# Sparse spike-driven MoE FFN: gate normalisation and capacity positions rearranged around the deferred gating step

A Trainium2 kernel in Tile, reviewed for correctness before it was run.

## The reference

~~~python
import numpy as np
import jax
import jax.numpy as jnp
def _softmax(x, axis=-1):
    return jax.nn.softmax(x, axis=axis)
def _gelu(x):
    return jax.nn.gelu(x, approximate=True)
def _silu(x):
    return jax.nn.silu(x)
def _sigmoid(x):
    return jax.nn.sigmoid(x)
def _layernorm(x, axis=-1, eps=1e-05):
    m = jnp.mean(x, axis=axis, keepdims=True)
    v = jnp.var(x, axis=axis, keepdims=True)
    return (x - m) / jnp.sqrt(v + eps)
def _scatter_add(tgt, idx, src, axis=0):
    return tgt.at[idx].add(src)
def _segment_sum(src, seg, n):
    return jax.ops.segment_sum(src, seg, n)
kernel_name = 'mk_adaln_ffn_d1_seqx_r4_637a3e'
def setup_inputs(seed: int=0):
    np.random.seed(seed)
    _w = jnp.asarray
    def _rec_inputs():
        import jax
        import jax.numpy as jnp
        _rk = jax.random.key(seed)
        x = -0.000125 + 0.9999 * jax.random.normal(jax.random.fold_in(_rk, 1), (32, 64, 256), jnp.float32)
        _lenS = 64 - jax.random.randint(jax.random.fold_in(_rk, 7), (32,), 0, max(1, 64 // 4) + 1, jnp.int32)
        _lenS2 = 64 - jax.random.randint(jax.random.fold_in(_rk, 8), (32,), 0, max(1, 64 // 4) + 1, jnp.int32)
        cond_1024 = jax.random.uniform(jax.random.fold_in(_rk, 11), (32, 256), jnp.float32, 0.0, 0.999927)
        return (x, cond_1024)
    x, cond_1024 = _rec_inputs()
    def _L0_cond_setup():
        import jax, jax.numpy as jnp
        import numpy as np
        DT = 0.001
        key = jax.random.key(seed)
        k1, k2 = jax.random.split(key)
        inputs = jax.random.normal(k1, (16, 512, 256), dtype=jnp.float32)
        initial_state = jax.random.uniform(k2, (16, 256), dtype=jnp.float32)
        return {'inputs': inputs, 'initial_state': initial_state}
    _L0_cond_all = _L0_cond_setup()
    _L0_cond_in = {k: v for k, v in _L0_cond_all.items() if k in ()}
    del _L0_cond_all
    def _L0_ffn_setup():
        import jax, jax.numpy as jnp
        import numpy as np
        HID, FFN, E, K = (256, 1024, 8, 2)
        CAP_FACTOR = 1.25
        key = jax.random.key(seed)
        k1, k2, k3, k4 = jax.random.split(key, 4)
        B, T = (4, 512)
        x = jax.random.normal(k1, (B, T, HID), dtype=jnp.float32)
        router_w = jax.random.normal(k2, (E, HID), dtype=jnp.float32) * 0.02
        w1 = jax.random.normal(k3, (E, HID, FFN), dtype=jnp.float32) * 0.02
        w2 = jax.random.normal(k4, (E, FFN, HID), dtype=jnp.float32) * 0.02
        return {'x': x, 'router_w': router_w, 'w1': w1, 'w2': w2}
    _L0_ffn_all = _L0_ffn_setup()
    _L0_ffn_in = {k: v for k, v in _L0_ffn_all.items() if k in ('router_w', 'w1', 'w2')}
    del _L0_ffn_all
    return {'x': x, 'cond_1024': cond_1024, 'L0_ffn_router_w': _L0_ffn_in['router_w'], 'L0_ffn_w1': _L0_ffn_in['w1'], 'L0_ffn_w2': _L0_ffn_in['w2']}
def reference(x, cond_1024, L0_ffn_router_w, L0_ffn_w1, L0_ffn_w2):
    import jax
    import jax.numpy as jnp
    def _L0_cond_ref(inputs, initial_state):
        import jax, jax.numpy as jnp
        import numpy as np
        DT = 0.001
        rates = jax.nn.relu(inputs) * DT
        c = initial_state[:, None, :] + jnp.cumsum(rates, axis=1)
        fl = jnp.floor(c)
        prev = jnp.concatenate([jnp.floor(initial_state)[:, None, :], fl[:, :-1, :]], axis=1)
        spikes = fl - prev
        return spikes / DT
    def _L0_ffn_ref(x, router_w, w1, w2):
        import jax, jax.numpy as jnp
        import numpy as np
        HID, FFN, E, K = (256, 1024, 8, 2)
        CAP_FACTOR = 1.25
        B, T, H = x.shape
        N = B * T
        x_flat = x.reshape(N, H)
        C = max(1, int(CAP_FACTOR * N / E * K))
        logits = x_flat @ router_w.T
        probs = jax.nn.softmax(logits, axis=-1)
        top_v, top_i = jax.lax.top_k(probs, K)
        top_v = top_v / jnp.sum(top_v, axis=-1, keepdims=True)
        out = jnp.zeros_like(x_flat)
        for k in range(K):
            eid = top_i[:, k]
            gate = top_v[:, k]
            onehot = jax.nn.one_hot(eid, E, dtype=jnp.int32)
            pos = jnp.take_along_axis(jnp.cumsum(onehot, axis=0), eid[:, None], axis=1)[:, 0] - 1
            keep = pos < C
            slot = jnp.where(keep, eid * C + pos, E * C)
            buf = jnp.zeros((E * C + 1, H), dtype=x.dtype).at[slot].add(x_flat * keep[:, None].astype(x.dtype))
            expert_in = buf[:E * C].reshape(E, C, H)
            h = jax.nn.gelu(jnp.einsum('ech,ehf->ecf', expert_in, w1), approximate=False)
            y = jnp.einsum('ecf,efh->ech', h, w2)
            tok = y.reshape(E * C, H)[jnp.minimum(slot, E * C - 1)]
            out = out + tok * (gate * keep.astype(x.dtype))[:, None]
        return out.reshape(B, T, H)
    x = x + _L0_ffn_ref(_L0_cond_ref(x, cond_1024), L0_ffn_router_w, L0_ffn_w1, L0_ffn_w2)
    return x
_drawn_inputs = setup_inputs
def setup_inputs(seed=0):
    import zlib
    import numpy as np
    out = dict(_drawn_inputs(seed))
    spreads = {}
    factors = {}
    for name, (base, spread) in spreads.items():
        noise = np.random.default_rng([zlib.crc32(name.encode()), seed]).standard_normal(out[name].shape)
        drawn = base * np.exp(spread * noise) if base else spread * noise
        out[name] = jnp.asarray(drawn.astype(out[name].dtype))
    for name, factor in factors.items():
        out[name] = (out[name] * factor).astype(out[name].dtype)
    return out
~~~

## The kernel before

This version read memory that it had not written, or went out of bounds:

~~~text
RuntimeError: Attempt to read data for sbuf tensor g0_344 (id: 91) accessed memory that's uninitialized
~~~

Parts that the change does not touch are left out, as marked.

~~~python
from contextlib import ExitStack
import concourse.bass as bass
import concourse.tile as tile
from concourse import mybir
from concourse._compat import with_exitstack
from concourse.ap import dram_disjoint_views
from concourse.masks import make_identity, make_upper_triangular
F32 = mybir.dt.float32
BF16 = mybir.dt.bfloat16
I32 = mybir.dt.int32
U32 = mybir.dt.uint32
AF = mybir.ActivationFunctionType
ALU = mybir.AluOpType
AX = mybir.AxisListType
PSUM = bass.MemoryType.PSUM
DT = 0.001
INV_DT = 999.99995
TINY = 2.0**-126
CAP_FACTOR = 1.25
def tiles_at_most(N, E, K):
    return (K * N + E * 127) // 128
@with_exitstack
# ... lines 23 to 31 left out
):
    nc = tc.nc
    P = 128
    B, T, H = x.shape
    E, _, FF = w1.shape
    N = B * T
    NB = N // P
    HC = H // P
    FC = FF // P
    WE = HC * FF
    assert WE == FC * H
    of = out.rearrange("b t h -> (b t) h")
    const = ctx.enter_context(tc.tile_pool(name="const", bufs=1))
    wpool = ctx.enter_context(tc.tile_pool(name="weights", bufs=1))
    dram = ctx.enter_context(tc.tile_pool(name="dram", bufs=1, space=bass.MemoryType.DRAM))
    cond_sb = const.tile([B, H], F32, name="cond_sb")
    nc.scalar.dma_start(cond_sb, cond)
    x_sb = const.tile([P, NB, H], F32, name="x_sb")
# ... lines 50 to 52 left out
    rw_sb = const.tile([E, H], F32, name="rw_sb")
    nc.scalar.dma_start(rw_sb, router_w)
    w2_sb = wpool.tile([P, E * WE], F32, name="w2_sb")
# ... lines 56 to 65 left out
    spk_dram = dram.tile([N, H], F32, name="spk_dram")
    y_dram = dram.tile([tiles_at_most(N, E, 2) * P, H], F32, name="y_dram")
    shape = (B, T, H, E, FF)
    bad_i = const.tile([P, 1], I32, name="bad_i")
# ... lines 70 to 78 left out
SB = 32
RE = 32
@with_exitstack
def sparse(ctx, tc, xf, x_sb, cond_sb, rw_sb, w1r, w2_sb, out, bad_i, shape):
    nc = tc.nc
    P = 128
    B, T, H, E, FF = shape
    K = 2
    N = B * T
    NB = N // P
    HC = H // P
    FC = FF // P
    WE = HC * FF
    CAP = max(1, int(CAP_FACTOR * N / E * K))
    JT = NB * SB // P
    BT = NB // JT
    W = 2
    JW = JT // W
    BW = NB // W
    D = P // RE
    Q = E // D
    FAR = 4096.0
    assert E * H <= FAR
    FEW = 2.0**100
    UP = 128.0
    TOP = 512.0
    sc = ctx.enter_context(tc.tile_pool(name="sc", bufs=1))
# ... lines 106 to 110 left out
    warm = sc.tile([P, 4], F32, name="warm")
    nc.vector.memset(warm, 0.0)
    nc.scalar.activation(warm, warm, AF.Sqrt)
    zero = sc.tile([P, 1], F32, name="zero")
    nc.vector.memset(zero, 0.0)
    busy = sc.tile([P, 512], BF16, name="busy")
    nc.vector.memset(busy, 0.0)
    selc = sc.tile([3 * B, B], BF16, name="selc")
    selt = sc.tile([3 * B, B, T], BF16, name="selt")
# ... lines 120 to 140 left out
    trib = sc.tile([P, P], F32, name="trib")
# ... lines 142 to 147 left out
    hid = sc.tile([P, HC], I32, name="hid")
    nc.gpsimd.iota(hid, pattern=[[P, HC]], base=0, channel_multiplier=1)
    hsq = sc.tile([P, HC], I32, name="hsq")
    hlo = sc.tile([P, HC], I32, name="hlo")
    hhi = sc.tile([P, HC], I32, name="hhi")
    nc.gpsimd.tensor_tensor(hsq, hid, hid, ALU.mult)
    C = E + 2
    rwc = sc.tile([P, HC, 3, C + 2], BF16, name="rwc")
    dm = sc.tile([P, P], BF16, name="dm")
# ... lines 157 to 161 left out
    tri = sc.tile([P, P], BF16, name="tri")
    make_upper_triangular(nc, tri)
    tri_up = sc.tile([P, P], BF16, name="tri_up")
    tri_next = sc.tile([P, P], BF16, name="tri_next")
# ... lines 166 to 173 left out
    iota_s = sc.tile([P, SB, BT], BF16, name="iota_s")
    iota(iota_s, [[1, SB], [0, BT]], base=1 + int(UP))
    ident = sc.tile([P, P], F32, name="ident")
    make_identity(nc, ident)
    turn_r = sc.tile([P, SB, BT], F32, name="turn_r")
    iota(turn_r, [[1, SB], [SB, BT]])
    block_r = sc.tile([1, SB, BT], F32, name="block_r")
    iota(block_r, [[0, SB], [1, BT]])
    one = sc.tile([1, 1], F32, name="one")
# ... lines 183 to 186 left out
    bias = sc.tile([P, C], BF16, name="bias")
    nc.gpsimd.memset(bias, 0.0)
    nc.gpsimd.memset(bias[0:1, E : E + 2], FEW)
    ones = sc.tile([P, P], BF16, name="ones")
    nc.gpsimd.memset(ones, 1.0)
    turn = sc.tile([P, 2], F32, name="turn")
    trs = sc.tile([P, P], BF16, name="trs")
    top = sc.tile([P, P], BF16, name="top")
    nc.gpsimd.memset(top, 0.0)
    diagonal(top, 0, TOP)
    iota_r = sc.tile([P, RE, JW], F32, name="iota_r")
    iota(iota_r, [[1, RE], [0, JW]], base=1 + int(TOP))
    info = sc.tile([P, JT, 4], BF16, name="info")
    nc.gpsimd.memset(info[:, :, 2], 1.0)
    w1_row = sc.tile([P, Q, 2], F32, name="w1_row")
    for d in range(D):
        iota(w1_row[d * RE : (d + 1) * RE], [[D * H, Q], [int(FAR), 2]], base=d * H)
    rwt = sc.tile([P, HC, E], F32, name="rwt")
    rtmp = sc.tile([P, HC, E], F32, name="rtmp")
# ... lines 206 to 213 left out
    gp = ctx.enter_context(tc.tile_pool(name="gp", bufs=1))
    w1g = gp.tile([P, W, Q, 2, FF], F32, name="w1g")
    def clear(w, q):
        nc.scalar.copy(w1g[:, w, q, 1, :], zero[:, 0:1].to_broadcast([P, FF]))
    big = ctx.enter_context(tc.tile_pool(name="big", bufs=1))
    work = ctx.enter_context(tc.tile_pool(name="work", bufs=6))
    fw = ctx.enter_context(tc.tile_pool(name="fw", bufs=2))
    psum = ctx.enter_context(tc.tile_pool(name="psum", bufs=1, space=PSUM))
    wide = [psum.tile([P, 512], F32, name=f"wide{i}") for i in range(4)]
    mid = [psum.tile([P, 512], F32, name=f"mid{i}") for i in range(2)]
    small = [psum.tile([P, 512], F32, name=f"small{w}") for w in range(W)]
# ... lines 225 to 234 left out
    con = big.tile([3 * B, H], BF16, name="con")
    ctmp = big.tile([B, H], F32, name="ctmp")
    ge = big.tile([P, NB, H], BF16, name="ge")
    sums = big.tile([P, NB], BF16, name="sums")
# ... lines 239 to 242 left out
    def steps(i, n=1):
        rel = work.tile([P, n, H], F32, name=f"rel{n}")
# ... lines 245 to 261 left out
    sel = big.tile([P, JT, SB, BT], BF16, name="sel")
    nxt = big.tile([P, JT, SB, BT], BF16, name="nxt")
    seld = big.tile([P, JT, SB, BT], BF16, name="seld")
    spt = big.tile([P, JT, HC, P], BF16, name="spt")
    best = big.tile([P, JT, 8], F32, name="best")
    oh = big.tile([P, W, E, JW], BF16, name="oh")
    valid = big.tile([P, JT], BF16, name="valid")
    sq = big.tile([P, JT], F32, name="sq")
    root = big.tile([P, JT], F32, name="root")
    gap = big.tile([P, JT], F32, name="gap")
    rk_w, lg_w, tok_w = [None] * W, [None] * W, [None] * W
    NH = 3
    cum = [None] * NH
    hit = [big.tile([P, Q, D, RE, JW], BF16, name=f"hit{n}") for n in range(NH)]
    more = big.tile([P, E, JW], BF16, name="more")
    most = big.tile([P, JW], F32, name="most")
    over = big.tile([P, JW], BF16, name="over")
    far = big.tile([P, W, Q], F32, name="far")
    idx = [
        [[big.tile([P, 1], U32, name=f"idx{w}{q}{k}") for k in range(2)] for q in range(Q)] for w in range(W)
# ... lines 282 to 294 left out
    def chain(w, between):
# ... lines 296 to 299 left out
        live = big.tile([P, BW], BF16, name=f"live{w}")
# ... lines 301 to 370 left out
            tell(flat, trs, src.rearrange("p e j -> p (e j)"), start=True, stop=False)
            tell(flat, top, src.rearrange("p e j -> p (e j)"), start=False, stop=False)
            for i, (of, j) in enumerate(before):
                last = i == len(before) - 1
                if n == 2 and of is more:
                    tell(
                        cum[n], ones, of[:, :, j : j + 1].to_broadcast([P, E, JW]), start=False, stop=last
                    )
                else:
                    tell(cum[n][:, :, 1], ones, of[:, :, j], start=False, stop=last)
        nc.vector.tensor_tensor(root[:, js], pv[:, :, 1], sq[:, js], ALU.subtract)
        nc.scalar.activation(root[:, js], root[:, js], AF.Relu)
        nc.scalar.activation(root[:, js], root[:, js], AF.Sqrt, scale=0.25)
        between("places")
        nc.vector.tensor_scalar(info[:, js, 3], ps[:, :, E], -2.0 * FEW, None, ALU.is_le)
        strike(members[w][-1], 0)
        nc.vector.scalar_tensor_tensor(info[:, js, 0], s1, 0.5, root[:, js], ALU.mult, ALU.add)
        if w:
            strike(members[w][0], 0)
        nc.vector.tensor_tensor(info[:, js, 1], s1, info[:, js, 0], ALU.subtract)
        ri = few(mid[1], Q * 4).rearrange("p (q c) -> p q c", c=4)
        want = [(n, j) for n in members[w] for j in range(JW)]
        for q in range(Q):
            for s in (slice(0, 1), slice(1, 4)):
                for n, j in want:
                    tell(
                        ri[:, q, s],
                        slots_to_rows(n, q, j),
                        info[:, tiles(n)[j], s],
                        start=(n, j) == want[0],
                        stop=(n, j) == want[-1],
                    )
            if q + 1 < Q:
                for n in reversed(members[w]):
                    strike(n, q + 1)
            nc.vector.tensor_scalar(
                idx[w][q][0], ri[:, q, 0:1], w1_row[:, q, 0:1], E * H - 1.0, ALU.add, ALU.min
            )
            nc.vector.tensor_tensor(far[:, w, q : q + 1], ri[:, q, 1:2], w1_row[:, q, 1:2], ALU.add)
            nc.vector.scalar_tensor_tensor(
                idx[w][q][1], ri[:, q, 3:4], -FAR, far[:, w, q : q + 1], ALU.mult, ALU.add
            )
            for k in range(2):
                nc.gpsimd.indirect_dma_start(
                    out=w1g[:, w, q, k, :],
                    out_offset=None,
                    in_=w1r,
                    in_offset=bass.IndirectOffsetOnAxis(ap=idx[w][q][k], axis=0),
                    bounds_check=E * H - 1,
                    oob_is_err=False,
                )
            between(f"rows{q}")
    place = sc.tile([P, 1], BF16, name="place")
    iota(place, [[1, 1]], channel_multiplier=1)
    blk_j = sc.tile([P, JT], F32, name="blk_j")
    iota(blk_j, [[BT, JT]])
    iota_p = sc.tile([P, P], BF16, name="iota_p")
    iota(iota_p, [[1, P]], base=1)
    iota_o = sc.tile([P, P], F32, name="iota_o")
    iota(iota_o, [[1, P]], base=1)
    own = sc.tile([P, D], F32, name="own")
    nc.gpsimd.memset(own, 0.0)
    for d in range(D):
        nc.gpsimd.memset(own[d * RE : (d + 1) * RE, d : d + 1], 1.0)
    what = sc.tile([P, JT, 3], BF16, name="what")
    nc.gpsimd.memset(what[:, :, 2], 1.0)
    xlim = sc.tile([P, 1], F32, name="xlim")
    nc.gpsimd.memset(xlim, -0.9 / (T * DT))
    flag = sc.tile([P, 10], BF16, name="flag")
    nc.gpsimd.memset(flag, 0.0)
    blk = sc.tile([P, JT], F32, name="blk")
    tok1 = sc.tile([P, JT], F32, name="tok1")
    spin(6)
    pieces(nc.vector, [con[c * B : (c + 1) * B, :] for c in range(3)], cond_sb, ctmp)
    for i, n in ((0, 1), (1, 1), (2, 1), (3, 1), (4, 1), (5, 1), (6, 1), (7, 1)):
        steps(i, n)
    for i in range(3):
        summed_up(i)
    for i in range(3):
        begun(i)
        floor(i)
    for i in range(3, BW):
        summed_up(i)
        begun(i)
        floor(i)
        if i == 3:
            nc.vector.tensor_scalar(hhi, hsq, 8, 9, ALU.logical_shift_right, ALU.logical_shift_left)
            nc.vector.tensor_scalar(hlo, hsq, 255, 1, ALU.bitwise_and, ALU.logical_shift_left)
        if i == 5:
            nc.vector.tensor_copy(rwc[:, :, 0, C + 1], hhi)
            nc.vector.tensor_copy(rwc[:, :, 1, C + 1], hlo)
    clear(0, 0)
    tp = few(small[1], HC * E).rearrange("p (c e) -> p c e", e=E)
    for c in range(HC):
        nc.tensor.transpose(tp[:, c, :], rw_sb[:, c * P : (c + 1) * P], ident[:E, :E])
    steps(8, 2)
    nc.scalar.activation(rwt, tp, AF.Copy, scale=INV_DT)
    steps(10, 2)
    pieces(nc.gpsimd, [rwc[:, :, c, :E] for c in range(3)], rwt, rtmp)
    def second_states(at):
        if at == "live":
            summed_up(8)
        if at == "ranks":
            tb = few(small[1], 2)
            tell(tb[:, 0:1], turn_r[0:1].rearrange("p s q -> p (s q)"), one, start=True, stop=True)
            tell(tb[:, 1:2], block_r.rearrange("p s q -> p (s q)"), one, start=True, stop=True)
            nc.scalar.copy(turn, tb)
            nc.gpsimd.tensor_scalar(trs, turn_r.rearrange("p s q -> p (s q)"), turn[:, 0:1], None, ALU.is_ge)
            nc.gpsimd.tensor_scalar(blk, blk_j, turn[:, 1:2], None, ALU.add)
            nc.gpsimd.tensor_copy(what[:, :, 1], blk)
            nc.gpsimd.tensor_scalar(tok1, blk, float(P), 1.0, ALU.mult, ALU.add)
            for i in (12, 14):
                steps(i, 2)
            begun(8)
            summed_up(9)
            begun(9)
        if at == "spikes":
            floor(8)
            summed_up(10)
            begun(10)
        if at == "logits":
            summed_up(11)
            begun(11)
        if at == "places":
            summed_up(12)
            begun(12)
        if at == "rows0":
            floor(9)
        if at == "rows1":
            for i in range(10, NB):
                floor(i)
                if i + 3 < NB:
                    summed_up(i + 3)
                    begun(i + 3)
    g0 = big.tile([P, JT], F32, name="g0")
    g1 = big.tile([P, JT], F32, name="g1")
    ohk = big.tile([P, K, JT, E], BF16, name="ohk")
    ohj = [oh[:, w].rearrange("p e j -> p j e") for w in range(W)]
    def choices(w):
        js = slice(w * JW, (w + 1) * JW)
        nc.vector.tensor_tensor(gap[:, js], best[:, js, 1], best[:, js, 0], ALU.subtract)
        nc.vector.tensor_scalar(valid[:, js], lg_w[w][:, :, E], 0.0, None, ALU.is_lt)
        nc.vector.tensor_tensor(ohk[:, 0, js], lg_w[w][:, :, :E], bc(best[:, js, 0], E), ALU.is_equal)
        nc.vector.tensor_tensor(ohk[:, 0, js], ohk[:, 0, js], ohj[w], ALU.mult)
        nc.vector.tensor_tensor(ohk[:, 1, js], ohj[w], ohk[:, 0, js], ALU.subtract)
    def others(at):
        if at == "live":
            nc.vector.tensor_reduce(most, cum[0].rearrange("p e j -> p j e"), AX.X, ALU.max)
            nc.vector.tensor_scalar(over, most, TOP + RE, None, ALU.is_gt)
            nc.vector.tensor_tensor(more, oh[:, 0], over.unsqueeze(1).to_broadcast([P, E, JW]), ALU.mult)
        if at in ("ranks", "spikes", "logits", "places"):
            spin(1, 256)
        if at == "spikes":
            choices(0)
    chain(0, second_states)
    clear(0, 1)
    clear(1, 0)
    clear(1, 1)
    chain(1, others)
    nc.scalar.activation(warm, zero[:, 0:1].to_broadcast([P, 4]), AF.Exp)
    spin(2)
    for w in range(W):
        tok_w[w] = few(small[w], JW)
        for j in range(JW):
            tell(
                tok_w[w][:, j : j + 1],
                sel[:, w * JW + j].rearrange("p s q -> p (s q)"),
                place,
                start=True,
                stop=True,
            )
    spin(2)
    choices(1)
    nc.scalar.activation(g1, gap, AF.Exp)
    nc.scalar.activation(warm, zero[:, 0:1].to_broadcast([P, 4]), AF.Gelu)
    cc = big.tile([P, K, JT], BF16, name="cc")
    for k in range(K):
        nc.vector.tensor_tensor(cc[:, k, :], ohk[:, k, :, k], valid, ALU.subtract)
    member = [big.tile([P, JW], BF16, name="member0"), big.tile([P, JT], BF16, name="member1")]
    spot = [big.tile([P, JW], BF16, name="spot0"), big.tile([P, JT], BF16, name="spot1")]
    nc.vector.tensor_tensor(member[0], valid[:, :JW], over, ALU.subtract)
    nc.vector.tensor_copy(member[1][:, :JW], over)
    nc.vector.tensor_copy(member[1][:, JW:], valid[:, JW:])
    cp = few(small[0], K * JT).rearrange("p (k j) -> p k j", k=K)
    tell(cp.rearrange("p k j -> p (k j)"), trs, cc.rearrange("p k j -> p (k j)"), start=True, stop=False)
    for j in range(JT - 1):
        tell(cp[:, :, j + 1 :], ones, bc(cc[:, :, j], JT - 1 - j), start=False, stop=j == JT - 2)
    at = [None] * W
    for w in range(W):
        n = (w + 1) * JW
        at[w] = few(small[w], n)
        tell(at[w], tri, member[w], start=True, stop=False)
        for j in range(n - 1):
            tell(
                at[w][:, j + 1 :],
                ones,
                member[w][:, j : j + 1].to_broadcast([P, n - 1 - j]),
                start=False,
                stop=j == n - 2,
            )
    spin(4)
    pos = big.tile([P, K, JT], F32, name="pos")
    nc.vector.tensor_tensor(pos, cp, tok1.unsqueeze(1).to_broadcast([P, K, JT]), ALU.add)
    nc.vector.tensor_tensor(g1, g1, g0, ALU.mult)
    g = big.tile([P, K, JT, E], F32, name="g")
    gsum = big.tile([P, JT, E], F32, name="gsum")
    gpc = big.tile([P, JT, E, 3], BF16, name="gpc")
    def gated():
        for w in range(W):
            nc.vector.tensor_tensor(spot[w], at[w], member[w], ALU.mult)
            js = slice(w * JW, (w + 1) * JW)
            nc.vector.tensor_copy(what[:, js, 0], tok_w[w])
        nc.vector.tensor_scalar(g0, g1, 1.0, None, ALU.add)
        nc.vector.tensor_tensor(tok1, tok1, what[:, :, 0], ALU.add)
        nc.vector.reciprocal(g0, g0)
        nc.vector.tensor_tensor(pos, cp, tok1.unsqueeze(1).to_broadcast([P, K, JT]), ALU.add)
        nc.vector.tensor_tensor(g1, g1, g0, ALU.mult)
        for k, gk in enumerate((g0, g1)):
            nc.vector.tensor_tensor(g[:, k], ohk[:, k], bc(gk, E), ALU.mult)
        for k in range(K):
            nc.vector.scalar_tensor_tensor(
                g[:, k, :, k], pos[:, k, :], float(CAP), g[:, k, :, k], ALU.is_le, ALU.mult
            )
        nc.vector.tensor_tensor(gsum, g[:, 0], g[:, 1], ALU.add)
        pieces(nc.vector, [gpc[:, :, :, c] for c in range(3)], gsum, g[:, 0])
    gate = big.tile([P, W, Q], F32, name="gate")
    back = big.tile([P, W, Q, P], F32, name="back")
    gr_w, ro_w = [None] * W, [None] * W
    def returns(w):
        gr = few(small[w], Q * D * 3).rearrange("p (q d c) -> p q d c", d=D, c=3)
        ro = few(small[w], Q)
        gr_w[w], ro_w[w] = gr, ro
        want = [(n, j) for n in members[w] for j in range(JW)]
        for q in range(Q):
            for n, j in want:
                tell(
                    gr[:, q].rearrange("p d c -> p (d c)"),
                    slots_to_rows(n, q, j),
                    gpc[:, tiles(n)[j], q * D : (q + 1) * D, :].rearrange("p d c -> p (d c)"),
                    start=(n, j) == want[0],
                    stop=(n, j) == want[-1],
                )
            for n, j in want:
                t = tiles(n)[j]
                tell(
                    ro[:, q : q + 1],
                    slots_to_rows(n, q, j),
                    spot[w][:, t : t + 1],
                    start=(n, j) == want[0],
                    stop=(n, j) == want[-1],
                )
    def returned(w):
        gd = big.tile([P, Q, D], F32, name=f"gd{w}")
        nc.vector.tensor_reduce(gd, gr_w[w], AX.X, ALU.add)
        ros = big.tile([P, Q], F32, name=f"ros{w}")
        nc.vector.tensor_copy(ros, ro_w[w])
        nc.vector.tensor_tensor(gd, gd, own.unsqueeze(1).to_broadcast([P, Q, D]), ALU.mult)
        nc.vector.tensor_reduce(gate[:, w, :], gd, AX.X, ALU.add)
        for q in range(Q):
            nc.vector.tensor_scalar(
                back[:, w, q, :], iota_o, ros[:, q : q + 1], gate[:, w, q : q + 1], ALU.is_equal, ALU.mult
            )
    xg = big.tile([P, W, H], F32, name="xg")
    idx_x = [big.tile([P, 1], U32, name=f"idx_x{w}") for w in range(W)]
    idx_s = [big.tile([P, 1], U32, name=f"idx_s{w}") for w in range(W)]
    def tokens(w):
        n = (w + 1) * JW
        onto = big.tile([P, n, P], BF16, name=f"onto{w}")
        nc.vector.tensor_tensor(onto, bc(spot[w], P), iota_p.unsqueeze(1).to_broadcast([P, n, P]), ALU.is_equal)
        to_ps = few(small[w], 3)
        for j in range(n):
            tell(to_ps, onto[:, j, :], what[:, j, :], start=j == 0, stop=j == n - 1)
        return to_ps
    def tokens_x(w, to_ps):
        to = big.tile([P, 3], F32, name=f"to{w}")
        nc.vector.tensor_copy(to, to_ps)
        tk = big.tile([P, 1], F32, name=f"tk{w}")
        nc.vector.scalar_tensor_tensor(tk, to[:, 1:2], float(P), to[:, 0:1], ALU.mult, ALU.add)
        nc.vector.tensor_copy(idx_x[w], tk)
        none = big.tile([P, 1], F32, name=f"none{w}")
        nc.vector.tensor_scalar(none, to[:, 2:3], -2.0 * N, 2.0 * N, ALU.mult, ALU.add)
        nc.vector.tensor_tensor(idx_s[w], tk, none, ALU.add)
        nc.gpsimd.indirect_dma_start(
            out=xg[:, w, :],
            out_offset=None,
            in_=xf,
            in_offset=bass.IndirectOffsetOnAxis(ap=idx_x[w], axis=0),
            bounds_check=N - 1,
            oob_is_err=False,
        )
    worst = big.tile([P, 10], F32, name="worst")
    xhigh = big.tile([P, W * Q], F32, name="xhigh")
    def check(n, op, value, col, parts=P):
        nc.vector.tensor_scalar(
            flag[:parts, n : n + 1], worst[:parts, col : col + 1], value, None, op
        )
    def checks():
        nc.vector.tensor_reduce(worst[:B, 0:1], cond_sb, AX.X, ALU.max)
        nc.vector.tensor_reduce(worst[:B, 1:2], cond_sb, AX.X, ALU.min)
        check(0, ALU.is_ge, 1.0, 0, B)
        check(1, ALU.is_lt, 0.0, 1, B)
        many = big.tile([P, 8], F32, name="many")
        for w in range(W):
            nc.vector.tensor_reduce(many[:, w : w + 1], lg_w[w][:, :, E], AX.X, ALU.min)
            nc.vector.tensor_reduce(many[:, 4 + w : 5 + w], spot[w], AX.X, ALU.max)
            nc.vector.tensor_reduce(many[:, 6 + w : 7 + w], rk_w[w][:, 0], AX.XY, ALU.max)
        for n in (1, 2):
            nc.vector.tensor_reduce(many[:, 1 + n : 2 + n], cum[n], AX.XY, ALU.max)
        nc.vector.tensor_reduce(worst[:, 3:4], many[:, 6:8], AX.X, ALU.max)
        check(3, ALU.is_gt, UP + SB, 3)
        nc.vector.tensor_reduce(worst[:, 8:9], many[:, 4:6], AX.X, ALU.max)
        check(8, ALU.is_gt, float(P), 8)
        nc.vector.tensor_reduce(worst[:, 4:5], many[:, 0:2], AX.X, ALU.min)
        check(4, ALU.is_lt, -4.0 * FEW, 4)
        nc.vector.tensor_reduce(worst[:, 5:6], many[:, 2:4], AX.X, ALU.max)
        check(5, ALU.is_gt, TOP + RE, 5)
        red = big.tile([P, W, JW], F32, name="red")
        for w in range(W):
            nc.vector.tensor_reduce(red[:, w], ohj[w], AX.X, ALU.add)
        flat = red.rearrange("p w j -> p (w j)")
        nc.vector.scalar_tensor_tensor(flat, valid, -float(K), flat, ALU.mult, ALU.add)
        nc.vector.tensor_tensor(flat, flat, flat, ALU.mult)
        nc.vector.tensor_reduce(worst[:, 6:7], flat, AX.X, ALU.max)
        check(6, ALU.is_gt, 0.5, 6)
        nc.vector.tensor_reduce(worst[:, 7:8], gap, AX.X, ALU.min)
        check(7, ALU.is_lt, -60.0, 7)
    order = [(w, q) for q in range(Q) for w in range(W)]
    hs, hts, ys = {}, {}, {}
    def add_rows(u, s):
        w, q = order[u]
        g = w1g[:, w, q]
        nc.vector.tensor_tensor(g[:, 0, s], g[:, 0, s], g[:, 1, s], ALU.add)
    def hidden(u, s):
        w, q = order[u]
        if u not in hs:
            hs[u] = fw.tile([P, FF], F32, name="h")
        nc.scalar.activation(hs[u][:, s], w1g[:, w, q, 0, s], AF.Gelu, scale=INV_DT)
    def turn_rows(u, cs):
        if u not in hts:
            hts[u] = fw.tile([P, FC, P], F32, name="ht")
        for c in cs:
            nc.tensor.transpose(
                wide[c // 4][:, c % 4 * P : (c % 4 + 1) * P], hs[u][:, c * P : (c + 1) * P], ident
            )
    def turned(copy, u, cs):
        lo, hi = cs[0], cs[-1] + 1
        copy(
            hts[u][:, lo:hi, :].rearrange("p c s -> p (c s)"),
            wide[lo // 4][:, lo % 4 * P : (lo % 4 + hi - lo) * P],
        )
    def second(u, cs):
        w, q = order[u]
        ys[u] = wide[2 + u % 2][:, :H]
        for c in cs:
            for d in range(D):
                at = (q * D + d) * WE + c * H
                nc.tensor.matmul(
                    ys[u][d * RE : (d + 1) * RE, :],
                    hts[u][:, c, d * RE : (d + 1) * RE],
                    w2_sb[:, at : at + H],
                    start=(c == 0),
                    stop=(c == FC - 1),
                )
    def taken(u):
        y = fw.tile([P, H], F32, name="y")
        nc.vector.tensor_copy(y, ys[u])
        ys[u] = y
    def look(u):
        n = NB // (W * Q)
        junk = fw.tile([P, n * H], BF16, name="junk")
        nc.scalar.activation(
            junk,
            x_sb[:, u * n : (u + 1) * n, :].rearrange("p i h -> p (i h)"),
            AF.Relu,
            bias=xlim,
            accum_out=xhigh[:, u : u + 1],
        )
    views = [v.rearrange("b t h -> (b t) h") for v in dram_disjoint_views(out, W)]
    def give(u):
        w, q = order[u]
        total = mid[w][:, :H]
        nc.tensor.matmul(total, back[:, w, q, :], ys[u], start=(q == 0), stop=(q == Q - 1))
        if q == Q - 1:
            o = fw.tile([P, H], F32, name="o")
            nc.vector.tensor_tensor(o, total, xg[:, w, :], ALU.add)
            nc.gpsimd.indirect_dma_start(
                out=views[w],
                out_offset=bass.IndirectOffsetOnAxis(ap=idx_s[w], axis=0),
                in_=o,
                in_offset=None,
                bounds_check=N - 1,
                oob_is_err=False,
            )
    def quarter(n):
        return slice(n * FF // 4, (n + 1) * FF // 4)
    def half(n):
        return slice(n * FF // 2, (n + 1) * FF // 2)
    for n in range(3):
        add_rows(0, quarter(n))
        hidden(0, quarter(n))
        turn_rows(0, (2 * n, 2 * n + 1))
        if n == 1:
            turned(nc.vector.tensor_copy, 0, (0, 1))
    add_rows(0, quarter(3))
    hidden(0, quarter(3))
    second(0, (0, 1))
    turn_rows(0, (6, 7))
# ... lines 778 to 822 left out
    nbad = big.tile([P, 1], F32, name="nbad")
# ... lines 824 to 826 left out
def general(ctx, tc, x_sb, cond_sb, rw_sb, w1, w2_sb, out, spk_dram, y_dram, shape):
    nc = tc.nc
    P = 128
    B, T, H, E, FF = shape
    K = 2
    N = B * T
    NB = N // P
    HC = H // P
    FC = FF // P
    WE = HC * FF
    CAP = max(1, int(CAP_FACTOR * N / E * K))
    NT = tiles_at_most(N, E, K)
    MAXT = -(-min(K * CAP, N) // P)
    GB = 4
    NG = NB // GB
    BG = GB * P // T
    of = out.rearrange("b t h -> (b t) h").rearrange("(i p) h -> p i h", p=P)
    gc = ctx.enter_context(tc.tile_pool(name="gc", bufs=1))
    w1_sb = gc.tile([P, E * WE], F32, name="w1_sb")
# ... lines 846 to 850 left out
    ident = gc.tile([P, P], F32, name="ident")
    make_identity(nc, ident)
    tri = gc.tile([P, P], F32, name="tri")
    make_upper_triangular(nc, tri)
    trib = gc.tile([P, P], F32, name="trib")
# ... lines 856 to 858 left out
    ones = gc.tile([P, P], F32, name="ones")
    nc.gpsimd.memset(ones, 1.0)
    def iota_f(name, shape, pattern, base=0, channel_multiplier=0):
        t_i = gc.tile(shape, I32, name=name + "_i")
        nc.gpsimd.iota(t_i, pattern=pattern, base=base, channel_multiplier=channel_multiplier)
        t_f = gc.tile(shape, F32, name=name)
# ... lines 865 to 871 left out
    slot_u = gc.tile([P, K, NB], U32, name="slot_u")
    gate = gc.tile([P, K, NB], F32, name="gate")
    idx_u = gc.tile([P, NT], U32, name="idx_u")
    off_i = gc.tile([P, NT], I32, name="off_i")
    with ExitStack() as s1:
        big = s1.enter_context(tc.tile_pool(name="big", bufs=1))
        work = s1.enter_context(tc.tile_pool(name="work", bufs=2))
        ps_c = s1.enter_context(tc.tile_pool(name="ps_c", bufs=2, space=PSUM))
        ps_t = s1.enter_context(tc.tile_pool(name="ps_t", bufs=2, space=PSUM))
        ps_1 = s1.enter_context(tc.tile_pool(name="ps_1", bufs=1, space=PSUM))
        initT = big.tile([P, HC, B], F32, name="initT")
        rwT = big.tile([P, HC, E], F32, name="rwT")
        for c in range(HC):
            tp = ps_t.tile([P, 512], F32, tag="tp", name=f"tpi{c}")
            nc.tensor.transpose(tp[:, :B], cond_sb[:B, c * P : (c + 1) * P], ident[:B, :B])
            nc.vector.tensor_copy(initT[:, c, :], tp[:, :B])
            tp = ps_t.tile([P, 512], F32, tag="tp", name=f"tpr{c}")
            nc.tensor.transpose(tp[:, :E], rw_sb[:, c * P : (c + 1) * P], ident[:E, :E])
            nc.vector.tensor_copy(rwT[:, c, :], tp[:, :E])
        lg_ps = ps_1.tile([P, NB, E], F32, name="lg_ps")
        for g in range(NG):
            rates = work.tile([P, GB, H], F32, name="rates")
# ... lines 894 to 896 left out
            spk = work.tile([P, HC, GB * P], F32, name="spk")
            for c in range(HC):
                cs = ps_c.tile([P, BG, T], F32, name="cs")
# ... lines 900 to 909 left out
                acc = work.tile([P, BG, T + 1], F32, name="acc")
                nc.vector.tensor_copy(acc[:, :, 0:1], ini)
                nc.vector.tensor_tensor(acc[:, :, 1:], cs, ini.to_broadcast([P, BG, T]), ALU.add)
                rnd = work.tile([P, BG, T + 1], I32, name="rnd")
                nc.vector.tensor_copy(rnd, acc)
                above = work.tile([P, BG, T + 1], F32, name="above")
# ... lines 916 to 925 left out
            spt = work.tile([P, GB, H], F32, name="spt")
            for i in range(GB):
# ... lines 928 to 935 left out
                tp = ps_t.tile([P, 512], F32, tag="tp", name=f"tps{g}_{i}")
# ... lines 937 to 946 left out
        pr = big.tile([P, NB, E], F32, name="pr")
        red = big.tile([P, NB], F32, name="red")
# ... lines 949 to 956 left out
        oh = big.tile([P, K, NB, E], F32, name="oh")
        top = big.tile([P, K, NB], F32, name="top")
        tmp = big.tile([P, NB, E], F32, name="tmp")
# ... lines 960 to 973 left out
        cum_ps = ps_1.tile([P, K * NB * E], F32, name="cum_ps")
        nc.tensor.matmul(cum_ps, tri, ohf, start=True, stop=True)
        tot_ps = ps_1.tile([P, K, NB, E], F32, name="tot_ps")
# ... lines 977 to 979 left out
        tot = big.tile([P, K, NB, E], F32, name="tot")
# ... lines 981 to 983 left out
        while d < NB:
            nxt = big.tile([P, K, NB, E], F32, name=f"sums{d}")
# ... lines 986 to 989 left out
        pos = big.tile([P, K, NB, E], F32, name="pos")
# ... lines 991 to 994 left out
        place = big.tile([P, K * NB], F32, name="place")
        nc.vector.tensor_reduce(place, pos.rearrange("p k b e -> p (k b) e"), AX.X, ALU.add)
        keep = big.tile([P, K * NB], F32, name="keep")
# ... lines 998 to 1001 left out
        kept = big.tile([P, K, E], F32, name="kept")
        nc.vector.tensor_scalar(kept, sums[:, :, NB - 1, :], float(CAP), None, ALU.min)
        rows = big.tile([P, E], F32, name="rows")
        nc.vector.tensor_tensor(rows, kept[:, 0, :], kept[:, 1, :], ALU.add)
        over = big.tile([P, E, MAXT], F32, name="over")
# ... lines 1007 to 1009 left out
        ntile = big.tile([P, E], F32, name="ntile")
# ... lines 1011 to 1013 left out
        while d < E:
            nxt = big.tile([P, E], F32, name=f"ends{d}")
# ... lines 1016 to 1018 left out
        base = big.tile([P, K, E], F32, name="base")
# ... lines 1020 to 1022 left out
        past = big.tile([P, NT, E], F32, name="past")
# ... lines 1024 to 1026 left out
        texp = big.tile([P, NT], F32, name="texp")
# ... lines 1028 to 1033 left out
        slot = big.tile([P, K * NB], F32, name="slot")
# ... lines 1035 to 1039 left out
        part_i = big.tile([P, K * NB], I32, name="part_i")
        nc.vector.tensor_scalar(part_i, slot_f.bitcast(I32), P - 1, None, ALU.bitwise_and)
        part = big.tile([P, K * NB], F32, name="part")
        nc.vector.tensor_copy(part, part_i)
        tl = big.tile([P, K * NB], F32, name="tl")
# ... lines 1045 to 1048 left out
        hit = big.tile([P, K * NB, NT], F32, name="hit")
# ... lines 1050 to 1052 left out
        idx_ps = ps_1.tile([P, NT], F32, name="idx_ps")
        for j in range(K * NB):
            i = j % NB
            sel = work.tile([P, P], F32, name="sel")
# ... lines 1057 to 1063 left out
    with ExitStack() as s2:
        xp = s2.enter_context(tc.tile_pool(name="xp", bufs=4))
        hp = s2.enter_context(tc.tile_pool(name="hp", bufs=2))
        yp = s2.enter_context(tc.tile_pool(name="yp", bufs=3))
        ps_x = s2.enter_context(tc.tile_pool(name="ps_x", bufs=1, space=PSUM))
        ps_h = s2.enter_context(tc.tile_pool(name="ps_h", bufs=3, space=PSUM))
        ps_ht = s2.enter_context(tc.tile_pool(name="ps_ht", bufs=2, space=PSUM))
        ps_y = s2.enter_context(tc.tile_pool(name="ps_y", bufs=2, space=PSUM))
        def first(t):
            xg = xp.tile([P, H], F32, name="xg")
# ... lines 1074 to 1086 left out
            xt_ps = ps_x.tile([P, HC, P], F32, name="xt_ps")
            for c in range(HC):
                nc.tensor.transpose(xt_ps[:, c, :], xg[:, c * P : (c + 1) * P], ident)
            xt = xp.tile([P, HC, P], F32, name="xt")
            nc.vector.tensor_copy(xt, xt_ps)
            h = hp.tile([P, FF], F32, name="h")
            for f in range(FF // 512):
                h_ps = ps_h.tile([P, 512], F32, name="h_ps")
# ... lines 1095 to 1104 left out
        def second(t, off, h):
            ht = hp.tile([P, FC, P], F32, name="ht")
            for f in range(FF // 512):
                ht_ps = ps_ht.tile([P, 4, P], F32, name="ht_ps")
# ... lines 1109 to 1112 left out
            y_ps = ps_y.tile([P, H], F32, name="y_ps")
# ... lines 1114 to 1121 left out
            y = yp.tile([P, H], F32, name="y")
# ... lines 1123 to 1131 left out
    with tc.tile_pool(name="op", bufs=4) as op:
        for i in range(NB):
            acc = x_sb[:, i, :]
            for k in range(K):
                yk = op.tile([P, H], F32, tag=f"yk{k}", name=f"yk{k}_{i}")
# ... lines 1137 to 1142 left out
                res = op.tile([P, H], F32, tag=f"res{k}", name=f"res{k}_{i}")
# ... lines 1144 to 1148 left out
_INS = ["x", "cond_1024", "L0_ffn_router_w", "L0_ffn_w1", "L0_ffn_w2"]
_OUTS = [((32, 64, 256), "float32")]
def kernel(**inputs):
# ... lines 1152 to 1158 left out
    for name in _INS:
        a = _np.ascontiguousarray(inputs[name])
        arrays[f"in_{name}_dram"] = a
        args.append(nc.dram_tensor(f"in_{name}_dram", a.shape, _mybir.dt.from_np(a.dtype), kind="ExternalInput").ap())
    for i, (shape, dtype) in enumerate(_OUTS):
        dt = _mybir.dt.from_np(_np.dtype(dtype))
        args.append(nc.dram_tensor(f"out_{i}_dram", shape, dt, kind="ExternalOutput").ap())
# ... lines 1166 to 1171 left out
~~~

## The change

The sparse path gathers only tokens that spike. It fetches up to two `w1` rows per token and expert, runs GELU and the second matmul, and scatters the gated sum plus `x` back. The change leaves the whole gate normalisation to `gated()`, where `g0` is formed as `1 + g1`, inverted and multiplied into `g1`. Vector work then no longer touches `g0` before the first expert unit starts, and the gate weights are produced once, beside the capacity positions and slot numbers.

~~~diff
--- before.py
+++ after.py
@@ -570,9 +570,8 @@
             )
     spin(4)
     pos = big.tile([P, K, JT], F32, name="pos")
     nc.vector.tensor_tensor(pos, cp, tok1.unsqueeze(1).to_broadcast([P, K, JT]), ALU.add)
-    nc.vector.tensor_tensor(g1, g1, g0, ALU.mult)
     g = big.tile([P, K, JT, E], F32, name="g")
     gsum = big.tile([P, JT, E], F32, name="gsum")
     gpc = big.tile([P, JT, E, 3], BF16, name="gpc")
     def gated():
~~~

## The check

The check is the build for the chip, then a run in the instruction-level simulator with its race detector on. The run must end, and the outputs must be finite and agree with the reference within bounds. The ways it can end:

A. it passes
B. a data race: two accesses to the same memory (SBUF, PSUM or DRAM) that nothing orders, a PSUM bank conflict among them
C. a semaphore race: a wait that different increments can meet, or an increment or clear that is not ordered with a wait and can change what the wait sees
D. deadlock or hang: instructions wait on each other for ever, whether the build finds the cycle, the simulator stops, or the run times out
E. NaN or inf turns up in an output or on the way
F. wrong values: finite, but they differ from the reference by more than the check allows
G. a read of memory that was never written or still holds another tile's data, or an access out of bounds
H. the build refuses the kernel: no space, an operand or instruction that the hardware rules do not allow, or a check of the builder such as low-precision accumulation
I. the chip stops the program with an error

## The review, before the run

Sizes: N=2048, NB=16, JT=4, W=2, JW=2, D=4, Q=2, CAP=640.

**The edited area.** `g1` is written in full by `activation(g1, gap, AF.Exp)`. `gap` is covered by `choices(0)` for columns 0:2 and `choices(1)` for 2:4. In `gated()`, `g0` is first written by `tensor_scalar(g0, g1, 1.0, ...)`, then inverted, then `g1` is multiplied once. The reported read of unwritten `g0` is gone and the gates are correct.

**Leftover early `pos`.** It reads `cp` and `tok1` before `tok1` holds the in-block position. Both are written by then: `tok1` by GpSimd at "ranks", `cp` by its matmul group. `gated()` adds `what[:, :, 0]` to `tok1` and recomputes `pos` before `is_le CAP`. The early result is overwritten, so it is only waste.

**PSUM.** `tok_w`, `cp`, `at`, `gr` and `ro` share the `small` banks, and `few` must give them separate columns because `gr` and `ro` live together. The `cp` group finishes before `at[0]` starts, so the later start does not cut an open sum. Each Vector operation here has one PSUM input, as the Trainium skill's PSUM page requires.

**Uninitialised reads.** `many` columns 0 to 7 are all written. `what` has its three columns filled. `xg` rows are all gathered, because an empty slot has index 0. `spot` and `what[..., 0]` are now first written in `gated()`, so it must be called before `tokens` and `returns`. Those calls are not shown.

**Semaphores, slots, deadlock.** Tile derives all of the waits. Removing one Vector instruction adds no dependency and no tile, and the preceding version already built.

**Scatter.** An empty slot gets `tk + 2N`, which is out of bounds and dropped. The two scatters use `dram_disjoint_views`.

**Least trusted: the second-row buffer `w1g[:, w, q, 1, :]`.** A token with one spike gets `idx[w][q][1]` of at least 4096, above `E * H - 1` = 2047, so the gather skips its row. A token with two spikes gets a real row there. The buffer must therefore be zeroed before its gather.

- (0,0): `clear(0, 0)` precedes `chain(0, ...)`. Correct.
- (1,0) and (1,1): cleared before `chain(1, others)`. Correct.
- (0,1): `chain(0, second_states)` runs `for q in range(Q)` and issues the gather into `w1g[:, 0, 1, 1, :]`. Only afterwards does `clear(0, 1)` run.

Tile keeps that write-after-write order. The copy of zeros waits for the gather and erases it, and `add_rows` then adds zeros. There is no race and no unwritten read: the row is lost silently. No shown line gathers it again.

How often it matters: the mean of relu(x)·0.001 is about 0.0004 per channel and step, or about 0.10 spikes per token over 256 channels. That gives about 10 two-spike tokens in 2048, and about 5 in window 0 (tokens 0 to 1023). Logits have spread near 28, so the first expert usually takes nearly all of the weight. It lies in experts 4 to 7 half of the time. About 2 or 3 output rows should therefore be computed from one spike instead of two.

Hidden values are near 20·n and `w2` is 0.02 over 1024 terms, so each such row is off by several units per element. Relative to the whole output this is near 0.1 in norm.

The result escapes only if seed 0 has no such token, the bounds are loose, or a flag sends the run to `general`. A token with three spikes would set that flag; about 0.4 are expected.

**Numerics otherwise.** Indices up to 255, places up to 127 and block numbers up to 15 are exact in BF16. The sums of squares are split into two parts. Gates are split into three pieces.

Chances: A 0.31, B 0.03, C 0.01, D 0.02, E 0.02, F 0.52, G 0.06, H 0.02, I 0.01.

Forecast: F

## The result

The version gave wrong values.

~~~text
output 0 (32, 64, 256): relative error 6.494e-02 (under 2e-2 is asked for); farthest at (8, 22, 182): 10.336838722229004 for 36.55542755126953
~~~

## The repair

A later version passed the same check. Against the failing version:

~~~diff
--- before.py
+++ after.py
@@ -486,18 +486,19 @@
             begun(9)
         if at == "spikes":
             floor(8)
             summed_up(10)
             begun(10)
         if at == "logits":
             summed_up(11)
             begun(11)
         if at == "places":
+            clear(0, 1)
             summed_up(12)
             begun(12)
         if at == "rows0":
             floor(9)
         if at == "rows1":
             for i in range(10, NB):
                 floor(i)
                 if i + 3 < NB:
                     summed_up(i + 3)
@@ -517,19 +518,18 @@
         if at == "live":
             nc.vector.tensor_reduce(most, cum[0].rearrange("p e j -> p j e"), AX.X, ALU.max)
             nc.vector.tensor_scalar(over, most, TOP + RE, None, ALU.is_gt)
             nc.vector.tensor_tensor(more, oh[:, 0], over.unsqueeze(1).to_broadcast([P, E, JW]), ALU.mult)
         if at in ("ranks", "spikes", "logits", "places"):
             spin(1, 256)
         if at == "spikes":
             choices(0)
     chain(0, second_states)
-    clear(0, 1)
     clear(1, 0)
     clear(1, 1)
     chain(1, others)
     nc.scalar.activation(warm, zero[:, 0:1].to_broadcast([P, 4]), AF.Exp)
     spin(2)
     for w in range(W):
         tok_w[w] = few(small[w], JW)
         for j in range(JW):
             tell(
~~~

## Which parts matter

Each of these was run through the same check:

- only the part of the repair at lines 495 to 495 (from `summed_up(12)`) of the failing version: gave wrong values, as before
- only the part of the repair at lines 526 to 526 (from `clear(0, 1)`) of the failing version: produced NaN or inf ("NonfiniteError: w1g_204 has 65024 nan elements, 99.21875%")

## Why

The fault is the place of one line. `clear(0, 1)` stands after `chain(0, second_states)`, while the gather into the same buffer is issued inside that call.

`clear(w, q)` writes zeros over `w1g[:, w, q, 1, :]`, which holds a slot's second `w1` row. Inside `chain(w, ...)`, the loop `for q in range(Q)` issues `nc.gpsimd.indirect_dma_start(` with `out=w1g[:, w, q, k, :]` for `k` 0 and 1, and Q is 8 // 4 = 2.

The `k` = 1 index carries an added `FAR` = 4096. It is taken off only where `info[:, js, 3]` says that the token has two spikes. With `bounds_check=E * H - 1` = 2047 and `oob_is_err=False`, a one-spike slot is skipped and must find zeros there. A two-spike slot receives a real row.

For three of the four pairs (w, q) the clear comes first in code order: `clear(0, 0)` before `chain(0, ...)`, and `clear(1, 0)` and `clear(1, 1)` before `chain(1, others)`. For (0, 1) the gather comes first. The two writes overlap, so they are kept in code order: the gather lands and the copy then replaces it with zeros. `add_rows` adds zeros, and the token is computed from one spike. Everything is written, ordered and finite, so only the comparison objects.

The size fits one lost row. A missing spike row changes a hidden value by about 13 in the root mean square. Through 1024 terms of `w2` at 0.02, and with a gate near one, that gives about 8.4 per output element, or about 134 in norm over 256 elements. By estimate the whole output has a norm near 2160: about 724 from `x`, and about 2040 from the 200 or so spiking rows expected. The ratio is about 0.06, against 6.494e-02 reported. The farthest element differs by about 26.2, roughly three times 8.4. It lies at (8, 22, 182), token 8·64 + 22 = 534, in the first half of the tokens.

The two partial runs, beside the pass of the whole repair, settle the cause:

- With `clear(0, 1)` added at "places" and the late call kept, the values stay wrong. The late copy still erases the gathered row.
- With only the late call removed, nothing zeroes the buffer, and slots that the gather skips keep the simulator's NaN. The message counts 65024 NaN elements at 99.21875%, so the view holds 65536 = 128 × 512, and 65024 = 127 × 512. One partition out of 128 is free of NaN, which fits a single two-spike slot in this unit.

Both halves are therefore needed, and together they move the zeroing ahead of the gather. `between("places")` runs before the `for q in range(Q)` loop, and `second_states` is passed only to `chain(0, ...)`, so the clear runs once and for the right buffer. This is a cure: the second row reaches `add_rows`.

The edit under review has no part in the fault. Deleting `nc.vector.tensor_tensor(g1, g1, g0, ALU.mult)` removed the read of unwritten `g0`, and the repair leaves that area alone. The earlier version contains the same late `clear(0, 1)`, but its run ended at the `g0` error before any output was compared.

The evidence does not settle which access raised the NaN report, since the lines that call `add_rows` for that unit are left out. That token 534 owns the one filled slot is likely but not shown by any run. The norm estimate assumes a two-norm, and the form of the error measure is not printed.

## On a chip

The fault would do the same harm on a chip: the ordered zero copy follows the gather and erases a real `w1` row, so that token's output is wrong with no error raised. This rests on the code and the order of its writes; no chip run is shown.

## The review in hindsight

The review was right in both letter and cause. The deciding step was to compare, pair by pair of (w, q), where the clear and the gather stand in code order. It found that `chain(0, second_states)` issues the gather into `w1g[:, 0, 1, 1, :]` and that "Only afterwards does `clear(0, 1)` run." From there, "The copy of zeros waits for the gather and erases it" rules out a race and an unwritten read, and leaves wrong finite values. The partial run that only adds an early clear, set against the whole repair that also drops the late one and passes, confirms it.

It also separated the edit from the fault by showing that `g0` is now written before it is read.

The estimate "About 2 or 3 output rows" was somewhat high, since the NaN count fits one filled slot in that unit. It was offered as an expectation over random tokens, so this does not weaken the argument. The predicted error, "near 0.1 in norm", was of the right size and well above the 2e-2 bound.

## What to carry to other kernels

When a gather skips out-of-bounds rows and those rows are read later as a background value, check that this value is written before the gather in code order. Check this for every buffer of the set, including loops hidden inside a called function. Dependency tracking keeps a later clear ordered, and so lets it erase the data without any race report. Moving such a clear takes both halves: an added early copy leaves the late one destructive, and removing the late one alone leaves skipped rows unwritten. When a change removes the error that ended a run early, review the rest of the kernel as if it had never been run.
